# A change to a kernel

A Trainium2 kernel in raw Bass. Each change is traced through the code before it is run; then its result is given, and at the end why.

## The inputs

From the reference program:

~~~python
kernel_name = 'mk_gnn_ffn_d2_gnn_r8_6d3f58'
~~~

The reference program's inputs, by name, type and shape:

~~~text
x: float32 [1250, 512]
src: int32 [41250]
dst: int32 [41250]
edge_attr_512: float32 [41250, 512]
L0_gnn_Wm: float32 [512, 512]
L0_gnn_bm: float32 [512]
L0_gnn_Wu: float32 [512, 1024]
L0_gnn_bu: float32 [512]
L0_gnn_gamma: float32 [512]
L0_gnn_beta: float32 [512]
L0_ffn_router_w: float32 [8, 512]
L0_ffn_w1_all: float32 [8, 256, 512]
L0_ffn_b1_all: float32 [8, 256]
L0_ffn_w2_all: float32 [8, 512, 256]
L0_ffn_b2_all: float32 [8, 512]
L1_gnn_eps: float32 []
L1_gnn_W1: float32 [512, 1024]
L1_gnn_b1: float32 [1024]
L1_gnn_g1: float32 [1024]
L1_gnn_be1: float32 [1024]
L1_gnn_W2: float32 [1024, 512]
L1_gnn_b2: float32 [512]
L1_gnn_g2: float32 [512]
L1_gnn_be2: float32 [512]
L1_ffn_gfc1_w: float32 [512, 512]
L1_ffn_gfc1_b: float32 [512]
L1_ffn_gfc2_w: float32 [8, 512]
L1_ffn_gfc2_b: float32 [8]
L1_ffn_W1: float32 [256, 512]
L1_ffn_b1: float32 [256]
L1_ffn_W2: float32 [512, 256]
L1_ffn_b2: float32 [512]
L1_ffn_ln_g: float32 [512]
L1_ffn_ln_b: float32 [512]
L1_ffn_tv_W1: float32 [8, 256, 512]
L1_ffn_tv_b1: float32 [8, 256]
L1_ffn_tv_W2: float32 [8, 512, 256]
L1_ffn_tv_b2: float32 [8, 512]
L1_ffn_tv_ln_g: float32 [8, 512]
L1_ffn_tv_ln_b: float32 [8, 512]
~~~

## The kernel

This version passes the check below. Parts that the changes do not touch are left out, as marked.

~~~python
from contextlib import ExitStack
import concourse.bass as bass
from concourse import mybir
F32 = mybir.dt.float32
F32R = mybir.dt.float32r
F16 = mybir.dt.float16
BF16 = mybir.dt.bfloat16
I32 = mybir.dt.int32
U32 = mybir.dt.uint32
ALU = mybir.AluOpType
ACT = mybir.ActivationFunctionType
AX = mybir.AxisListType.X
P = 128
NODES, D, EDGES = 1250, 512, 41250
# ... lines 15 to 20 stand in the diff
TABLE = BATCHES + 7
ROWS_IN = BATCHES + SLOTS
NPAD = 1280
SRC_PAD = 1250
QSTEP = 2000
STEPS = 64
VISITS_MAX = (BATCHES * STEPS + 2) // SLOTS
HOT = 32
SIDE = 26
MAIN = 112
TO_INT = 12582912.0
EXPERTS, FF = 8, 256
# ... lines 33 to 41 left out
BANKS = 8
CHUNK = 384
SUB = CHUNK // P
PARTS = -(-NODES // CHUNK)
# ... lines 46 to 57 stand in the diff
                  ("be2", 4), ("gfc1_b", 4)]:
    VEC[_name] = (_at, _at + _n)
    _at += _n
NVEC = _at
def psum_jobs():
# ... lines 63 to 65 left out
    for t in range(TILES + LAG):
        if t < TILES:
            jobs.append(("update", t))
        jobs += [("router", g) for g, (_, at, _) in enumerate(GROUPS) if at == t]
        jobs += [("rank", g) for g, (_, _, at) in enumerate(GROUPS) if at == t]
        jobs += [("index", g) for g, (_, _, at) in enumerate(GROUPS) if at + 1 == t]
# ... lines 72 to 79 left out
    jobs += [("gates",)] + [("rows", r) for r in range(3)] + [("b1m",)]
# ... lines 81 to 100 left out
def gnn_ffn_kernel(nc, a, out, counts, picked_rows, expert_rows):
    job_number = psum_jobs()
    norm_number = norm_calls()
    with ExitStack() as ctx:
        def sb(name, shape, dt=F32):
            return ctx.enter_context(nc.sbuf_tensor(name, shape, dt))
# ... lines 107 to 113 stand in the diff
        late = sb("late", [P, TILES * NPAD])
        U = sb("U", [P, 8 * NODES])
        W = sb("W", [P, 8192])
        rows = sb("rows", [P, 3, D])
        with nc.sbuf_tensor("hi", [P, GROUP, D], F32R) as hi, nc.sbuf_tensor("lo", [P, GROUP, D], F32R) as lo:
            pass
        spare = sb("spare", [P, 2 * GROUP * D])
        ident = sb("ident", [P, P])
        vec = sb("vec", [P, NVEC])
        small = sb("small", [P, 208])
        rng = sb("rng", [2, TABLE + 8], I32)
        AT3 = AT[0:TP, :].rearrange("p (s n) -> p s n", s=TILES)
        ATX = late[0:TP, :].rearrange("p (s n) -> p s n", s=TILES)
        def view(region, at, parts, *shape):
            n = 1
            for s in shape:
                n *= s
            v = region[0:parts, at:at + n]
            if len(shape) == 2:
                return v.rearrange("p (a b) -> p a b", a=shape[0])
            return v
        X = view(XR, 0, TP, TILES, D)
        ZT = view(U, 0, P, KT, NPAD)
        UP = KT * NPAD
        def slot_view(region, at, n, s):
            return region[:, at + s * n:at + (s + 1) * n]
        edge_rows = [XR[:, 0:GROUP * D], XR[:, GROUP * D:2 * GROUP * D], spare[:, 0:GROUP * D]]
        src_hot = [slot_view(spare, 2048, 250, s).bitcast(BF16).rearrange("p (j n) -> p j n", j=GROUP) for s in range(SLOTS)]
        key_hot = [slot_view(spare, 2800, 400, s).bitcast(BF16).rearrange("p (j n) -> p j n", j=GROUP) for s in range(SLOTS)]
# ... lines 143 to 145 left out
        NT = TABLE * GROUP
        idx = W[:, 6144:6144 + 2 * NT].bitcast(I32)
        quot = view(W, 6848, P, NT)
        dst_f = view(U, UP, P, NT)
        src_f = view(U, UP + 352, P, NT)
        key_all = view(U, UP + 704, P, TABLE, 2 * GROUP)
        src_rem = view(U, UP + 1408, P, NT)
# ... lines 153 to 178 left out
        pick_row = view(W, 7396 + 748, TP, PICKS)
# ... lines 180 to 191 left out
        rw = route(680, 2, TILES)
# ... lines 193 to 196 left out
        tri = sb("tri", [TP, TP], BF16)
        ones_b = sb("ones_b", [TP, TP], BF16)
        moe_n = sb("moe_n", [1, EXPERTS + 14], I32)
        iota8 = sb("iota8", [TP, EXPERTS])
        router_w = sb("router_w", [P, KT, EXPERTS])
        UT = view(U, 0, P, 8, NODES)
        eyeps = view(U, UP + 4700, TP, TP)
        w_msg = view(W, 0, P, KT, D)
        joint = [w_msg[:, :, i * P:(i + 1) * P] for i in range(KT)]
        w_upd = view(W, 2048, P, 8, D)
        upd = [view(U, UP + s * D, TP, D) for s in range(2)]
        act_out = [view(U, UP + (2 + s) * D, TP, D) for s in range(2)]
        bias_part = [view(W, 3072 + s * D, TP, D) for s in range(2)]
        moe_w1 = [U[:, UP + 2048:UP + 2048 + W1_COLS], W[:, 4096:4096 + W1_COLS]]
        moe_w2 = [view(W, s * 1024, P, 2, D) for s in range(2)]
        tok = [view(spare, s * SUB * D, P, SUB, D) for s in range(2)]
        HTf = HT[:, :, :].rearrange("p k n -> p (k n)")
        h0T = [view(HTf, t * KT * TP, P, KT, TP) for t in range(TILES)]
        own = [view(U, 7849 + t * D, TP, D) if t < 4 else view(HTf, (t - 4) * D, TP, D) for t in range(TILES)]
        h1T = [view(HTf, 3072 + t % RING * KT * TP, P, KT, TP) for t in range(TILES)]
# ... lines 217 to 223 stand in the diff
        gfc1 = view(late, 8192, P, KT, D)
        ffn_w1 = view(late, 10240, P, KT * FF)
        ffn_w2 = view(late, 11264, P, 2 * D)
        tv_w2 = view(W, 0, P, EXPERTS, 2 * D)
        tv_rows = view(U, UP, EXPERTS + 1, FF + 3 * D)
        gfc2 = view(U, UP + 1800, P, KT, EXPERTS)
        gfc2_b = view(U, UP + 1840, 1, EXPERTS)
        gB9 = view(U, UP + 1900, EXPERTS + 1, 2, TP)
        ghmB = view(U, 4000, P, KT, P)
        ffn_hidden = view(U, 0, P, 2, NODES)
        hi_half, lo_half = (v[:, :, :].rearrange("p a (b d) -> p (a b) d", b=2) for v in (hi, lo))
        psum = [ctx.enter_context(nc.psum_tensor(f"psum{b}", [P, 512], F32)) for b in range(BANKS)]
        ln_st = sb("ln_st", [TP, TILES, 6])
        ln_mv = sb("ln_mv", [TP, TILES, 2])
        ln_rs = sb("ln_rs", [TP, TILES])
        ln_ve = sb("ln_ve", [TP, TILES])
        ln_nb = sb("ln_nb", [TP, TILES])
        bn_scale = sb("bn_scale", [P, 12])
        bn_shift = sb("bn_shift", [P, 12])
        deg_inv = sb("deg_inv", [TP, TILES])
        rng_f = sb("rng_f", [2, TABLE])
        zeros = sb("zeros", [P, D], BF16)
        one_r = sb("one_r", [P, P], F32R)
# ... lines 247 to 269 left out
        idx_in, x_in, vec_in, wmsg_in, wupd_in, rows_in = (sem(n) for n in (
# ... lines 271 to 273 left out
        tables = sem("tables")
        table_T = sem("table_T")
# ... lines 276 to 279 left out
        rows_landed = [sem(f"edge_rows_landed{s}") for s in range(SLOTS)]
        keys_ready = [sem(f"keys_ready{s}") for s in range(SLOTS)]
        hot_ready = [sem(f"hot_ready{s}") for s in range(SLOTS)]
        sums_full = [sem(f"sums_full{s}") for s in range(SLOTS)]
        sums_copied = [sem(f"sums_copied{s}") for s in range(SLOTS)]
        sums_T = [sem(f"sums_T{s}") for s in range(SLOTS)]
        counts_full = [sem(f"counts_full{s}") for s in range(SLOTS)]
        flushed = [sem(f"flushed{s}") for s in range(SLOTS)]
# ... lines 288 to 292 left out
        dummy_set, h1_stored, placed, picked = sem("dummy_set"), sem("h1_stored"), sem("placed"), sem("picked")
# ... lines 294 to 305 left out
        gathered = [sem(f"gathered{t}") for t in range(TILES)]
        cover_ready, cover_full = sem("cover_ready"), sem("cover_full")
        counts_done, counts_safe, counts_stored, counts_restored = (sem(n) for n in (
            "counts_done", "counts_safe", "counts_stored", "counts_restored"))
        converted = {n: sem(f"converted_by_{n}") for n in ("act", "dve", "pool")}
        var_ready, inv_std_ready = sem("var_ready"), sem("inv_std_ready")
        bmB_ready = sem("bmB_ready")
        gelu_done, beta_added = sem("gelu_done"), sem("beta_added")
        degrees_known, bias_parts, own_ready = sem("degrees_known"), sem("bias_parts"), sem("own_ready")
        side_full, side_copied = sem("side_full"), sem("side_copied")
        h1_ready, pair_b1_set = sem("h1_ready"), sem("pair_b1_set")
        logits_in, exp_done, carried = sem("logits_in"), sem("exp_done"), sem("carried")
        xh_done, bias_done = sem("xh_done"), sem("bias_done")
        over_ready = sem("over_ready")
# ... lines 320 to 328 left out
        class Place:
            def __init__(self, eng, with_base=False):
                self.eng = eng
                self.batch, self.step, self.steps, self.more = (
                    eng.alloc_register(n) for n in ("batch", "step", "steps", "more"))
                eng.reg_mov(self.batch, 0)
                eng.reg_mov(self.step, 0)
                self.load()
            def at(self):
                return self.eng.snap(self.batch, min_val=0, max_val=ROWS_IN - 1)
            def load(self):
                self.eng.reg_load(self.steps, rng[0:1, bass.ds(self.at(), 1)])
            def advance(self):
                eng = self.eng
                eng.reg_add(self.step, self.step, 1)
                eng.reg_sub(self.more, self.steps, self.step)
                eng.reg_alu(self.more, self.more, 1, ALU.min)
                eng.reg_mul(self.step, self.step, self.more)
                eng.reg_add(self.batch, self.batch, 1)
                eng.reg_sub(self.batch, self.batch, self.more)
                self.load()
        def rounds(eng):
            eng.wait_ge(rng_ready, 1)
            return eng.value_load(rng[0:1, TABLE:TABLE + 1], min_val=BATCHES // SLOTS, max_val=VISITS_MAX)
# ... lines 353 to 356 left out
        class Chunk:
# ... lines 358 to 364 left out
            def load(self):
                at = self.eng.snap(self.expert, min_val=0, max_val=EXPERTS + 8)
# ... lines 367 to 377 left out
            def advance(self):
                eng = self.eng
                eng.reg_add(self.part, self.part, 1)
                eng.reg_sub(self.more, self.parts, self.part)
                eng.reg_alu(self.more, self.more, 1, ALU.min)
                eng.reg_mul(self.part, self.part, self.more)
                eng.reg_add(self.expert, self.expert, 1)
                eng.reg_sub(self.expert, self.expert, self.more)
                self.load()
        def chunk_rounds(eng):
            eng.wait_ge(chunks_ready, 1)
            return eng.value_load(moe_n[0:1, EXPERTS + 11:EXPERTS + 12], min_val=EXPERTS // 2 - 1, max_val=CHUNKS_MAX // 2 - 1)
# ... lines 390 to 397 left out
        def bank(job):
            return psum[Q(job) % BANKS]
# ... lines 400 to 403 left out
        def half_slot(eng, layer, k):
            n = layer * 2 * TILES + k
            if n >= 2 * GROUP:
                eng.wait_ge(split_used, n - 2 * GROUP + 1)
            return n % (2 * GROUP)
        block = ctx.enter_context(nc.Block())
        @block.sync
        def _(sp):
            def load_rows(s, first):
                sp.dma_start(edge_rows[s], a["edge_attr"][bass.ds(first, GROUP * P), :]
                             .rearrange("(p j) d -> p (j d)", j=GROUP)).then_inc(rows_landed[s], 16)
            sp.dma_start(idx, a["edges"]).then_inc(idx_in, 16)
# ... lines 416 to 428 stand in the diff
                for s in range(SLOTS):
                    if not (isinstance(i, int) and i == 0):
                        sp.wait_ge(sums_full[s], i)
                    if not (isinstance(i, int) and i == 0 and s == 0):
                        load_rows(s, sp.snap(place.at() * (GROUP * P)))
# ... lines 434 to 439 stand in the diff
                    sp.dma_start(router_w[:, :, :], a["router_w"]).then_inc(landed["router_w"], 16)
            with sp.Fori(SIDE, n_rounds) as i:
                one_round(i)
            sp.wait_ge(over_ready, 1)
            over_reg = sp.alloc_register("over")
            sp.reg_load(over_reg, over)
            many = sp.snap(over_reg, min_val=0, max_val=1)
# ... lines 447 to 450 left out
            sp.sem_inc(counts_safe, 1)
            with sp.If(many > 0):
                for s in range(TILES):
# ... lines 454 to 464 stand in the diff
                sp.dma_start(moe_w2[s], a["moe_w2"][bass.ds(e, 1), :, :, :].rearrange("e p k f -> p (e k) f")).then_inc(moe_in[s], 16)
            for t in range(TILES):
                if t == TILES - 1:
# ... lines 468 to 476 stand in the diff
            load_weights(1, ahead.weights())
            ahead.advance()
            with sp.Fori(0, rest) as i:
                for s in range(2):
                    expert = ahead.weights()
                    sp.wait_ge(moe_copied[s], i * 3 + (3 + s))
                    load_weights(s, expert)
                    ahead.advance()
            for s in range(2):
# ... lines 486 to 493 stand in the diff
            full(sp, ("gin", 1, NC3 - 1, 1))
            sp.dma_start(gfc1, a["gfc1"]).then_inc(landed["tv_w1"], 16)
            sp.dma_start(tv_w1, a["tv_w1"]).then_inc(landed["tv_w1"], 16)
# ... lines 497 to 503 left out
            for t in range(TILES):
# ... lines 505 to 508 left out
                sp.dma_start(out[t * TP:t * TP + MAIN, :], X[0:MAIN, t, :]).then_inc(stored, 16)
                sp.dma_start(out[t * TP + MAIN:(t + 1) * TP, :], X[MAIN:TP, t, :]).then_inc(stored, 16)
            sp.wait_ge(stored, 32 * TILES)
        @block.gpsimd
        def _(pl):
            pl.memset(U[:, 0:KT * NPAD], 0.0).then_inc(zeroed, 1)
# ... lines 515 to 517 left out
            pl.affine_select(out=ident[:, :], in_=ident[:, :], compare_op=ALU.not_equal, fill=1.0, base=0,
                             pattern=[[-1, P]], channel_multiplier=1).then_inc(consts, 1)
            pl.iota(step_base, pattern=[[WIN, STEPS]], base=0, channel_multiplier=0,
                    allow_small_or_imprecise_dtypes=True).then_inc(consts, 1)
            pl.iota(iota_src, pattern=[[1, TP]], base=0, channel_multiplier=0,
                    allow_small_or_imprecise_dtypes=True).then_inc(consts, 1)
            pl.iota(iota_key, pattern=[[QSTEP, TILES], [1, WIN]], base=0, channel_multiplier=0,
                    allow_small_or_imprecise_dtypes=True).then_inc(consts, 1)
            pl.iota(iota_dst, pattern=[[1, HOT]], base=0, channel_multiplier=0,
                    allow_small_or_imprecise_dtypes=True).then_inc(consts, 1)
            pl.iota(iota8[:, :], pattern=[[1, EXPERTS]], base=0, channel_multiplier=0,
                    allow_small_or_imprecise_dtypes=True).then_inc(consts, 1)
            pl.memset(tri[:, :], 1.0).then_inc(pool, 1)
            pl.memset(ones_b[:, :], 1.0).then_inc(pool, 1)
            pl.memset(moe_n[:, :], 1).then_inc(pool, 1)
# ... lines 533 to 539 stand in the diff
            pl.wait_ge(vec_in, 32)
            pl.tensor_scalar(eps1, eps_in, 1.0, None, ALU.add).then_inc(pool, 1)
            def inv_std(name, i):
                pl.wait_ge(var_ready, norm_number[name, i] + 1)
# ... lines 544 to 548 left out
            def scale_and_shift(name, t):
                inv_std(name, t)
                pl.wait_ge(inv_std_ready, norm_number[name, t] + 1)
                pl.tensor_scalar(ln_nb[:, t:t + 1], ln_mv[:, t, 0:1], ln_rs[:, t:t + 1], -1.0, ALU.mult, ALU.mult).then_inc(shift_ready, 1)
            for t in range(TILES):
                scale_and_shift("h0", t)
            pl.wait_ge(counts_safe, 1)
            for s in range(TILES):
                if CONVERT[s] == "pool":
# ... lines 558 to 564 stand in the diff
            pl.wait_ge(degrees_known, 1)
            for t in range(TILES + 1):
                if t < TILES:
                    if t >= 2:
                        pl.wait_ge(own_ready, t - 1)
                    pl.tensor_scalar(bias_part[t % 2], joint_b, has_edge[:, t:t + 1], None, ALU.mult).then_inc(bias_parts, 1)
# ... lines 571 to 575 left out
            pl.iota(iota_row, pattern=[[1, P]], base=0, channel_multiplier=0,
                    allow_small_or_imprecise_dtypes=True).then_inc(consts, 1)
            pl.iota(no_row, pattern=[[1, SPARE_COLUMNS]], base=PICK_ROWS, channel_multiplier=0,
# ... lines 579 to 584 left out
            pl.tensor_scalar(eyeps, ident[0:TP, 0:TP], eps1, None, ALU.mult).then_inc(pool, 1)
            def take_list(to, table, chunk, count):
                pl.tensor_copy(to, table[:, bass.ds(chunk.column(), SUB)]).then_inc(listed, 1)
                chunk.advance()
                pl.wait_ge(listed, count)
                pl.sem_inc(passed, 1)
            def gather(s, chunk, count):
                take_list(fetch_list[s], row_index, chunk, count)
                for r in range(SUB):
                    pl.indirect_dma_start(tok[s][:, r, :], None, picked_rows[:, :],
                                          bass.IndirectOffsetOnAxis(ap=fetch_list[s][:, r:r + 1], axis=0)).then_inc(tok_in[s], 16)
# ... lines 596 to 602 stand in the diff
            pl.wait_ge(index_ready, 2)
            def store(s, i, count):
                for r in range(SUB):
# ... lines 606 to 611 left out
                    pl.indirect_dma_start(expert_rows[:, :], bass.IndirectOffsetOnAxis(ap=store_list[s][:, r:r + 1], axis=0),
# ... lines 613 to 622 left out
            for t in range(TILES):
                pl.wait_ge(h2_ready, t + 1)
                pl.tensor_tensor(X[:, t, :], X[:, t, :], H[:, t, :], ALU.add).then_inc(xh_done, 1)
# ... lines 626 to 630 left out
            emptied(pl, ("rows", 0))
            emptied(pl, ("rows", 2))
            for t in range(TILES):
                pl.wait_ge(h3_ready, t + 1)
                emptied(pl, ("h3_T", t))
                pl.tensor_tensor(H[:, t, :], H[:, t, :], rows[0:TP, 0, :], ALU.add).then_inc(bias_done, 1)
                pl.tensor_tensor(X[:, t, :], X[:, t, :], rows[0:TP, 2, :], ALU.add).then_inc(bias_done, 1)
            for t in range(TILES + 1):
                if t < TILES:
                    inv_std("y", t)
                if 1 <= t <= TILES - ADDED_LAST:
                    pl.wait_ge(y_ready, t)
                    pl.tensor_tensor(X[:, t - 1, :], X[:, t - 1, :], H[:, t - 1, :], ALU.add).then_inc(out_ready, 1)
        @block.scalar
        def _(ac):
            ac.wait_ge(dve, 2)
            for at, w, src in ((0, 64, zeros), (64, 1, ones), (65, 63, zeros)):
                nc.scalar.activation(one_r[:, at:at + w], src[:, 0:1].broadcast_to([P, w]), ACT.Copy).then_inc(one_r_set, 1)
            for s in range(TILES):
                nc.scalar.activation(ATX[:, s, :], zeros[0:TP, 0:1].broadcast_to([TP, NPAD]), ACT.Copy).then_inc(zeroed, 1)
# ... lines 651 to 655 left out
            def copy_sums(s, i):
                ac.wait_ge(sums_full[s], i + 1)
                ac.wait_ge(sums_T[s], i + 1)
                nc.scalar.activation(sums[s], psum[s][:, 0:P], ACT.Copy).then_inc(sums_copied[s], 1)
            def split_half(layer, k):
                r, s = divmod(k, TILES)
                at = half_slot(ac, layer, k)
                if layer * 2 * TILES + k >= 2 * GROUP:
                    ac.wait_ge(split_lo, layer * 2 * TILES + k - 2 * GROUP + 1)
                nc.scalar.activation(hi_half[0:TP, at, :], H[:, s, r * 256:(r + 1) * 256], ACT.Copy).then_inc(split_hi, 1)
            n_rounds = rounds(ac)
            for i in range(SIDE):
                for s in range(SLOTS):
# ... lines 669 to 675 left out
                    if v == OWN_AT - 1:
                        ac.wait_ge(side_full, KT + 1)
                        nc.scalar.activation(joint_b, psum[6][0:TP, :], ACT.Copy).then_inc(side_copied, 1)
                    if OWN_AT <= v < OWN_AT + OWN * TILES and (v - OWN_AT) % OWN == OWN - 1:
                        t = (v - OWN_AT) // OWN
                        ac.wait_ge(side_full, KT + 2 + t)
                        nc.scalar.activation(own[t], psum[6][0:TP, :], ACT.Copy).then_inc(side_copied, 1)
# ... lines 683 to 693 left out
            for k in range(2 * GROUP):
                split_half(0, k)
                if k == 1:
                    for s in range(TILES):
                        if CONVERT[s] == "act":
                            to, ex = in_place(s)
                            nc.scalar.activation(to, ex, ACT.Copy).then_inc(converted["act"], 1)
# ... lines 701 to 788 left out
            for t in range(TILES):
                ac.wait_ge(y_scaled, t + 1)
                ac.wait_ge(inv_std_ready, norm_number["y", t] + 1)
                nc.scalar.activation(H[:, t, :], H[:, t, :], ACT.Identity, scale=ln_rs[:, t:t + 1],
                                     bias=no_bias[0:TP, :]).then_inc(y_ready, 1)
        @block.vector
        def _(ve):
            for s in range(SLOTS):
                ve.sem_inc(flushed[s], 1)
            steps = [0]
            def did(ins):
                steps[0] += 1
                ins.then_inc(dve, 1)
            def settle():
                ve.wait_ge(dve, steps[0])
            def chain(ins):
                did(ins)
                settle()
# ... lines 807 to 810 left out
            def normalize(dst, src, name, t):
                ve.wait_ge(inv_std_ready, norm_number[name, t] + 1)
                return nc.vector.tensor_scalar(dst, src, ln_mv[:, t, 0:1], ln_rs[:, t:t + 1], ALU.subtract, ALU.mult)
            did(nc.vector.memset(ones[:, :], 1.0))
            did(nc.vector.memset(zeros[:, :], 0.0))
            did(nc.vector.memset(g9[:, :], 1.0))
            did(nc.vector.memset(no_bias, 0.0))
            did(nc.vector.memset(lnc[:, :], 1.0 - EXPERTS * MERGE))
            settle()
            did(nc.vector.memset(lnc[0:EXPERTS, :], MERGE))
# ... lines 821 to 861 stand in the diff
                nc.vector.tensor_tensor(src_hot[s], iota_src.unsqueeze(1).broadcast_to([P, GROUP, TP]),
                                        src_rem[:, bass.ds(b * GROUP, GROUP)].unsqueeze(2).broadcast_to([P, GROUP, TP]),
                                        ALU.is_equal)
                ve.wait_ge(keys_ready[s], i + 1)
                for j in range(GROUP):
                    nc.vector.tensor_scalar(key_hot[s][:, j, :], iota_key, keys[s][:, j:j + 1], None, ALU.is_equal)
# ... lines 868 to 877 stand in the diff
                ve.wait_ge(counts_full[s], i + 2)
                into = ATX[:, :, bass.ds(at, WIN)]
                nc.vector.tensor_tensor(into, psum[SLOTS + s][0:TP, 0:TILES * WIN].rearrange("p (q w) -> p q w", q=TILES), into, ALU.add)
                ve.wait_ge(sums_T[s], i + 2)
                into = ZT[:, :, bass.ds(at, WIN)]
                nc.vector.tensor_tensor(into, psum[s][:, P:2 * P].rearrange("p (k w) -> p k w", k=KT)[:, :, 0:WIN], into,
# ... lines 884 to 892 stand in the diff
                                           op0=ALU.is_le, op1=ALU.mult).then_inc(cover_ready, 1)
            ve.wait_ge(zeroed, TILES + 1)
# ... lines 895 to 901 stand in the diff
                if i == 1:
                    ve.wait_ge(cover_full, 1)
                    chain(nc.vector.tensor_reduce(depth, psum[7][0:1, 0:BATCHES], AX, ALU.max))
                    chain(nc.vector.tensor_scalar(depth, depth, float(F32R_SAFE // (GROUP * P)), None, ALU.is_gt))
                    nc.vector.tensor_copy(over, depth).then_inc(over_ready, 1)
                if i < TILES:
                    layer_norm_stats(H[:, i, :], i)
            with ve.Fori(SIDE, n_rounds) as i:
                one_round(i)
            for s in range(SLOTS):
                ve.wait_ge(flushed[s], n_rounds + 1)
            ve.sem_inc(counts_done, 1)
            ve.wait_ge(counts_safe, 1)
            def split_half(layer, k):
                r, s = divmod(k, TILES)
                at = half_slot(ve, layer, k)
                ve.wait_ge(split_hi, layer * 2 * TILES + k + 1)
                nc.vector.tensor_tensor(lo_half[0:TP, at, :], H[:, s, r * 256:(r + 1) * 256],
                                        hi_half[0:TP, at, :].bitcast(F32), ALU.subtract).then_inc(split_lo, 1)
            for k in range(TILES + 5):
                if k < TILES and CONVERT[k] == "dve":
                    to, ex = in_place(k)
                    nc.vector.tensor_copy(to, ex).then_inc(converted["dve"], 1)
# ... lines 925 to 963 left out
            def place(g, ts):
# ... lines 965 to 1055 left out
            nc.vector.tensor_scalar(moe_n[:, EXPERTS + 11:EXPERTS + 12], rounds_f, 1.0, None, ALU.subtract).then_inc(chunks_ready, 1)
# ... lines 1057 to 1064 left out
            nc.vector.tensor_tensor(top_v, top_v, per_node(rtmp), ALU.subtract).then_inc(logits_in, 1)
            rest = chunk_rounds(ve)
            def copy_tokens(s, i):
                for f in range(KT):
                    ve.wait_ge(tok_T[s], i * KT + (f + 1))
                    nc.vector.tensor_copy(tokT[s][:, f, :], psum[f][:, 0:CHUNK]).then_inc(tokT_copied[s], 1)
# ... lines 1071 to 1073 left out
            def copy_out(s, i):
                for r in range(SUB):
# ... lines 1076 to 1079 left out
                    nc.vector.tensor_tensor(moe_o[s][:, r, :], psum[6 + b][:, :], moe_b2[s], ALU.add).then_inc(moe_copied[b], 1)
# ... lines 1081 to 1094 left out
            did(nc.vector.tensor_reduce(rsum, top_v, AX, ALU.add))
            chain(nc.vector.tensor_tensor(rtmp, top_v[:, :, 0], top_v[:, :, 1], ALU.add))
            chain(nc.vector.scalar_tensor_tensor(out=rtmp, in0=rsum, scalar=1e-9, in1=rtmp, op0=ALU.mult, op1=ALU.add))
            chain(nc.vector.reciprocal(rtmp, rtmp))
            for k in range(2):
                did(nc.vector.tensor_tensor(rw[:, k, :], top_v[:, :, k], rtmp, ALU.mult))
# ... lines 1101 to 1109 stand in the diff
                    split_half(1, t - 2)
            for k in range(TILES - 1, 2 * TILES):
                split_half(1, k)
            for name, arr, n_out, normed, off, gv, bv in (("up", UT, 8, up_norm, 0, "g1", "be1"),
                                                          ("down", HT, KT, down_norm, 8, "g2", "be2")):
                for h in range(n_out):
                    for q, (c, w) in enumerate(COLS):
                        emptied(ve, (name, h, q))
                        did(nc.vector.bn_stats(ch_stats[:, 6 * q:6 * q + 6], arr[:, h, c:c + w]))
                    settle()
# ... lines 1120 to 1124 left out
                    chain(nc.vector.tensor_tensor(sc, ch_rstd, vec[:, g0:g0 + 1], ALU.mult))
                    chain(nc.vector.tensor_tensor(sh, ch_mv[:, 0:1], sc, ALU.mult))
                    nc.vector.tensor_tensor(sh, vec[:, b0:b0 + 1], sh, ALU.subtract).then_inc(normed, 1)
            for t in range(TILES):
# ... lines 1129 to 1131 left out
                frees(nc.vector.tensor_tensor(X[:, t, :], bank(job)[0:TP, :], X[:, t, :], ALU.add), job)
                emptied(ve, job)
                layer_norm_stats(X[:, t, :], t)
# ... lines 1135 to 1137 left out
            chain(nc.vector.tensor_reduce(ghm, gsum.rearrange("p (o q) -> p o q", o=KT), AX, ALU.add))
            chain(nc.vector.tensor_scalar(ghm, ghm, 1.0 / NODES, None, ALU.mult))
            nc.vector.tensor_copy(ghmB, ghm.unsqueeze(2).broadcast_to([P, KT, P])).then_inc(ghm_ready, 1)
# ... lines 1141 to 1146 left out
            nc.vector.tensor_copy(gB9[:, 0, :], g9[0:EXPERTS + 1, :].broadcast_to([EXPERTS + 1, TP])).then_inc(g_ready, 1)
# ... lines 1148 to 1153 left out
            for w, tv, ready in merges:
                if ready is w2m_ready:
                    ve.wait_ge(landed["tv_w2"], 16)
                for e in range(EXPERTS):
                    ins = nc.vector.scalar_tensor_tensor(out=w, in0=tv[e], scalar=gB[:, e:e + 1], in1=w,
# ... lines 1159 to 1169 left out
            for t in range(TILES):
# ... lines 1171 to 1178 left out
                nc.vector.scalar_tensor_tensor(out=h, in0=h, scalar=ln_mv[:, t, 0:1], in1=rows[0:TP, 1, :],
                                               op0=ALU.subtract, op1=ALU.mult).then_inc(y_scaled, 1)
            for t in range(TILES - ADDED_LAST, TILES):
                ve.wait_ge(y_ready, t + 1)
                nc.vector.tensor_tensor(X[:, t, :], X[:, t, :], H[:, t, :], ALU.add).then_inc(last_ready, 1)
        @block.tensor
        def _(pe):
# ... lines 1186 to 1188 left out
            def take(job, loops=0):
# ... lines 1190 to 1192 left out
                return psum[n % BANKS]
# ... lines 1194 to 1201 left out
            pe.wait_ge(tables, 1)
            nc.tensor.transpose(psum[0][0:TABLE, 0:P], b_min, ident[:, :])
            nc.tensor.transpose(psum[1][0:TABLE, 0:P], b_max, ident[:, :]).then_inc(table_T, 1)
            pe.wait_ge(tables, 2)
            nc.tensor.matmul(psum[2][:, 0:TABLE], base_wide, ident[0:TABLE, 0:TABLE], start=True, stop=True).then_inc(table_T, 1)
            pe.wait_ge(tables, 3)
            nc.tensor.transpose(psum[3][0:2, 0:TABLE], stat, ident[0:TABLE, 0:TABLE]).then_inc(table_T, 1)
            def beside(v):
                if JOINT_AT <= v < ROW_AT:
                    n, k = divmod(v - JOINT_AT, KT)
                    if v == JOINT_AT:
                        pe.wait_ge(wmsg_in, 16)
                        pe.wait_ge(wupd_in, 16)
                    left, right, ends = w_msg[:, k, n * P:(n + 1) * P], w_upd[:, KT + k, :], KT
                elif ROW_AT <= v < OWN_AT:
                    n, k = KT, v - ROW_AT
                    if k == 0:
                        pe.wait_ge(bmB_ready, 1)
                    left, right, ends = bmB[:, k, 0:TP], w_upd[:, KT + k, :], KT
# ... lines 1221 to 1226 stand in the diff
                        left, right, ends = h0T[t][:, k, :], w_upd[:, k, :], OWN
                    else:
                        pe.wait_ge(rows_in, 16)
                        left, right, ends = ones[0:1, 0:TP], rows[0:1, 0, :], OWN
# ... lines 1231 to 1234 left out
                mm = nc.tensor.matmul(psum[6][0:left.shape[-1], :], left, right, start=(k == 0), stop=(k == ends - 1))
                if k == ends - 1:
                    mm.then_inc(side_full, 1)
            def visit(s, i):
# ... lines 1239 to 1241 left out
                for j in range(GROUP):
                    for f in range(KT):
                        mm = nc.tensor.matmul(psum[s][HOT * f:HOT * (f + 1), 0:P], dst_hot[s][:, j, :],
                                              edge_rows[s][:, j * D + f * P:j * D + (f + 1) * P], start=(j == 0),
                                              stop=(j == GROUP - 1), tile_position=(0, HOT * f))
                mm.then_inc(sums_full[s], 1)
                for j in range(GROUP):
                    mm = nc.tensor.matmul(psum[SLOTS + s][0:TP, 0:TILES * WIN], src_hot[s][:, j, :], key_hot[s][:, j, :],
                                          start=(j == 0), stop=(j == GROUP - 1))
                mm.then_inc(counts_full[s], 1)
                if isinstance(i, int):
                    beside(i * SLOTS + s)
                pe.wait_ge(sums_copied[s], i + 1)
                nc.tensor.transpose(psum[s][:, P:2 * P], sums[s], ident[:, :]).then_inc(sums_T[s], 1)
            n_rounds = rounds(pe)
# ... lines 1257 to 1293 left out
            def degrees_turned():
# ... lines 1295 to 1297 left out
                for t in range(TILES):
                    q, at = divmod(t, 4)
# ... lines 1300 to 1561 left out
def kernel(**inputs):
    import numpy as np
    import concourse.bacc as bacc
    from concourse.bass_utils import run_bass_kernel_spmd
    g = {k: np.asarray(v) for k, v in inputs.items()}
    def kxm(w):
        return np.ascontiguousarray(w.reshape(-1, P, w.shape[1]).transpose(1, 0, 2))
    def by_partition(i, fill):
        last = np.broadcast_to(fill, (TABLE * GROUP * P - EDGES,)).astype(np.int32)
        return np.concatenate([i, last]).reshape(TABLE, P, GROUP).transpose(1, 0, 2).reshape(P, -1)
# ... lines 1572 to 1578 stand in the diff
        "rows": np.stack([g["L0_gnn_bu"], g["L0_gnn_gamma"], g["L0_gnn_beta"]]),
        "vec": np.ascontiguousarray(np.concatenate([cols(g[n]) for n in (
            "L0_gnn_bm", "L1_gnn_b1", "L1_gnn_g1", "L1_gnn_be1", "L1_gnn_b2", "L1_gnn_g2",
            "L1_gnn_be2", "L1_ffn_gfc1_b")], axis=1)),
        "eps": g["L1_gnn_eps"].reshape(1, 1),
        "router_w": kxm(g["L0_ffn_router_w"].T),
        "moe_w1": np.stack([np.concatenate([kxm(w.T).reshape(P, -1), cols(b)], axis=1)
                            for w, b in zip(g["L0_ffn_w1_all"], g["L0_ffn_b1_all"])]),
        "moe_w2": np.stack([kxm(w.T) for w in g["L0_ffn_w2_all"]]),
# ... lines 1588 to 1590 left out
        "gfc2_b": g["L1_ffn_gfc2_b"].reshape(1, EXPERTS),
        "ffn_w1": kxm(g["L1_ffn_W1"].T).reshape(P, -1), "ffn_w2": kxm(g["L1_ffn_W2"].T).reshape(P, -1),
        "tv_w1": np.stack([kxm(w.T).reshape(P, -1) for w in g["L1_ffn_tv_W1"]], axis=1),
        "tv_w2": np.stack([kxm(w.T).reshape(P, -1) for w in g["L1_ffn_tv_W2"]], axis=1),
        "tv_rows": np.concatenate([np.concatenate([g["L1_ffn_tv_" + n], g["L1_ffn_" + n][None]]) for n in (
# ... lines 1596 to 1600 left out
    out = nc.dram_tensor("out", (NODES, D), F32, kind="ExternalOutput").ap()
    counts = nc.dram_tensor("counts", (TP, TILES * NPAD), F32, kind="Internal").ap()
    picked_rows = nc.dram_tensor("picked_rows", (PICK_ROWS, D), F32, kind="Internal").ap()
    expert_rows = nc.dram_tensor("expert_rows", (PICK_ROWS + SPARE_COLUMNS, D), F32, kind="Internal").ap()
    gnn_ffn_kernel(nc, aps, out, counts, picked_rows, expert_rows)
    r = run_bass_kernel_spmd(nc, [{f"in_{n}": v for n, v in f.items()}], core_ids=[0])
    return r.results[0]["out"]
~~~

## The check

Each version is built for the chip and then run in the instruction-level simulator with its race detector on. The run must end, and the outputs must be finite and agree with the reference within bounds. A version can fail by a data race, a semaphore race, a deadlock, NaN or inf, wrong values, a read of memory that it has not written, or a refusal by the build. The simulator fills memory that was never written with NaN and refuses most reads of bytes that still belong to an earlier tile. The race detector takes semaphore waits and drains, with what follows from them, as order. Queue order serves between TensorE's matmuls and transposes, except in the row-tile case below; on another engine it does not order a compute instruction's write after an earlier compute instruction's read, whatever the distance. It also counts as data races, when nothing orders them, two engines on one PSUM bank and 32-partition quadrant, reads included; two matmuls from different row tiles of one tiling mode into one bank and quadrant; and two Pool instructions in which different Q7 cores both read or both write the same 16 partitions, the cores being counted from each operand's start partition. A wait on an engine's compute instruction covers its earlier compute instructions. Most reads of SBUF or PSUM bytes last written under another tensor's name are refused, padding included.

## Change 1, to the kernel above

~~~diff
--- before.py
+++ after.py
@@ -15,6 +15,7 @@
 TILES, TP = 10, 125
 KT = D // P
 GROUP = 4
+X_LOADS = 3
 SLOTS = 3
 WIN = 20
 BATCHES = -(-EDGES // (GROUP * P))
@@ -46,12 +47,12 @@
 COLUMNS = EXPERTS * PARTS * SUB
 SPARE_COLUMNS = COLUMNS + PARTS * SUB
 PICKS = 2 * TILES
-PICK_ROWS = TP * (1 + PICKS)
+PICK_ROWS = P * (1 + PICKS)
 CHUNKS_MAX = EXPERTS + (2 * NODES - EXPERTS) // CHUNK
 W1_COLS = KT * FF + 2
 GROUPS = [(range(0, 3), 5, 6), (range(3, 6), 8, 9), (range(6, 9), 11, 12), (range(9, 10), 12, 12)]
 LAG, RING = 2, 3
-JOINT_AT, ROW_AT, OWN_AT, OWN = 3, 3 + KT * KT, 3 + KT * KT + KT, KT + 1
+JOINT_AT, ROW_AT, OWN_AT, OWN = 6, 6 + KT * KT, 6 + KT * KT + KT, KT + 1
 VEC = {}
 _at = 0
 for _name, _n in [("bm", 4), ("b1", 8), ("g1", 8), ("be1", 8), ("b2", 4), ("g2", 4),
@@ -107,7 +108,8 @@
         def sem(name):
             return ctx.enter_context(nc.semaphore(name))
         XR = sb("X", [P, TILES * D])
-        H = sb("H", [TP, TILES, D])
+        HR = sb("H", [P, TILES, D])
+        H = HR[0:TP, :, :]
         HT = sb("HT", [P, KT, NODES])
         with nc.sbuf_tensor("AT", [P, TILES * NPAD], F32R) as AT:
             pass
@@ -217,7 +219,7 @@
         tokT = [view(HTf, s * KT * CHUNK, P, KT, CHUNK) for s in range(2)]
         hidden = [view(U, s * 2 * CHUNK, P, 2, CHUNK) for s in range(2)]
         moe_o = [view(U, 1536 + s * SUB * D, P, SUB, D) for s in range(2)]
-        back = [view(U, t * 2 * D, TP, 2, D) if t < TILES - 1 else view(HTf, 0, TP, 2, D) for t in range(TILES)]
+        back = [view(U, t * 2 * D, P, 2, D) if t < TILES - 1 else view(HTf, 0, P, 2, D) for t in range(TILES)]
         w1 = view(W, 4096, P, KT, HID)
         w2 = view(W, 0, P, 8, D)
         tv_w1 = view(late, 0, P, EXPERTS, KT * FF)
@@ -416,13 +418,11 @@
             load_rows(0, 0)
             sp.dma_start(vec[:, :], a["vec"]).then_inc(vec_in, 16)
             sp.dma_start(eps_in, a["eps"].broadcast_to([TP, 1])).then_inc(vec_in, 16)
-            x_rows = a["x"].rearrange("(t p) d -> p t d", p=TP)
             def load_x(to):
-                sp.dma_start(to[0:MAIN, :, :], x_rows[0:MAIN, :, :]).then_inc(x_in, 16)
-                sp.dma_start(to[MAIN:TP, :, :], x_rows[MAIN:TP, :, :]).then_inc(x_in, 16)
-            load_x(H)
+                for t in range(0, TILES, GROUP):
+                    sp.dma_start(to[:, t:min(t + GROUP, TILES), :], a["x"][:, t:min(t + GROUP, TILES), :]).then_inc(x_in, 16)
+            load_x(HR)
             sp.dma_start(w_msg, a["w_msg"]).then_inc(wmsg_in, 16)
-            sp.dma_start(w_upd, a["w_upd"]).then_inc(wupd_in, 16)
             n_rounds = rounds(sp)
             place = Place(sp)
             def one_round(i):
@@ -434,6 +434,10 @@
                     place.advance()
             for i in range(SIDE):
                 one_round(i)
+                if i == 0:
+                    sp.dma_start(w_upd[:, KT:2 * KT, :], a["w_upd"][:, KT:2 * KT, :]).then_inc(wupd_in, 16)
+                if i == 2:
+                    sp.dma_start(w_upd[:, 0:KT, :], a["w_upd"][:, 0:KT, :]).then_inc(wupd_in, 16)
                 if i == 3:
                     sp.dma_start(rows[:, :, :], a["rows"].unsqueeze(0).broadcast_to([P, 3, D])).then_inc(rows_in, 16)
                 if i == 6:
@@ -454,11 +458,11 @@
                     wait_converted(sp, s)
                 sp.dma_start(late[0:TP, :], counts).then_inc(counts_restored, 16)
                 sp.wait_ge(counts_restored, 16)
-            load_x(X)
-            sp.dma_start(picked_rows[0:TP, :].rearrange("p (h d) -> p h d", h=2), zeros[0:TP, :].bitcast(F32).unsqueeze(1)
-                         .broadcast_to([TP, 2, D // 2])).then_inc(dummy_set, 16)
+            load_x(XR[:, :].rearrange("p (t d) -> p t d", t=TILES))
+            sp.dma_start(picked_rows[0:P, :].rearrange("p (h d) -> p h d", h=2), zeros[:, :].bitcast(F32).unsqueeze(1)
+                         .broadcast_to([P, 2, D // 2])).then_inc(dummy_set, 16)
             def by_pick(rows):
-                return rows[TP:PICK_ROWS, :].rearrange("(k t p) d -> t p k d", k=2, t=TILES)
+                return rows[P:PICK_ROWS, :].rearrange("(k t p) d -> t p k d", k=2, t=TILES)
             def load_weights(s, e):
                 sp.dma_start(moe_w1[s], a["moe_w1"][bass.ds(e, 1), :, :].rearrange("e p n -> p (e n)")).then_inc(moe_in[s], 16)
                 sp.dma_start(moe_b2[s], a["moe_b2"][bass.ds(e, 1), :].broadcast_to([P, D])).then_inc(moe_in[s], 16)
@@ -468,9 +472,7 @@
                     emptied(sp, ("update", TILES - 1))
                     load_weights(0, 0)
                 sp.wait_ge(h1_ready, t + 1)
-                for at, to in ((0, MAIN), (MAIN, TP)):
-                    sp.dma_start(by_pick(picked_rows)[t, at:to, :, :], H[at:to, t, :].unsqueeze(1).broadcast_to([to - at, 2, D]))\
-                      .then_inc(h1_stored, 16)
+                sp.dma_start(by_pick(picked_rows)[t], HR[:, t, :].unsqueeze(1).broadcast_to([P, 2, D])).then_inc(h1_stored, 16)
             rest = chunk_rounds(sp)
             ahead = Chunk(sp, "ahead")
             ahead.advance()
@@ -486,8 +488,7 @@
                 sp.wait_ge(moe_stored[s], rest * (16 * SUB) + 16 * SUB)
             sp.wait_ge(moe_drained, 1)
             for t in range(TILES):
-                for at, to in ((0, MAIN), (MAIN, TP)):
-                    sp.dma_start(back[t][at:to, :, :], by_pick(expert_rows)[t, at:to, :, :]).then_inc(gathered[t], 16)
+                sp.dma_start(back[t], by_pick(expert_rows)[t]).then_inc(gathered[t], 16)
             sp.wait_ge(h2_ready, TILES)
             sp.dma_start(w1, a["w1"]).then_inc(landed["w1"], 16)
             sp.dma_start(w2, a["w2"]).then_inc(landed["w2"], 16)
@@ -533,7 +534,7 @@
             pl.wait_ge(pool, 5)
             pl.affine_select(out=tri[:, :], in_=tri[:, :], compare_op=ALU.is_gt, fill=0.0, base=0,
                              pattern=[[1, TP]], channel_multiplier=-1).then_inc(consts, 1)
-            pl.iota(pick_row, pattern=[[TP, PICKS]], base=TP, channel_multiplier=1,
+            pl.iota(pick_row, pattern=[[P, PICKS]], base=P, channel_multiplier=1,
                     allow_small_or_imprecise_dtypes=True).then_inc(consts, 1)
             pl.iota(chunk_steps, pattern=[[CHUNK, 4]], base=0, channel_multiplier=0,
                     allow_small_or_imprecise_dtypes=True).then_inc(consts, 1)
@@ -558,7 +559,7 @@
                     to, ex = in_place(s)
                     pl.tensor_copy(to, ex).then_inc(converted["pool"], 1)
             pl.wait_ge(rows_in, 16)
-            pl.wait_ge(x_in, 64)
+            pl.wait_ge(x_in, 32 * X_LOADS)
             for t in range(TILES):
                 pl.tensor_tensor(X[:, t, :], X[:, t, :], rows[0:TP, 2, :], ALU.add).then_inc(beta_added, 1)
             pl.wait_ge(side_copied, KT + 1 + TILES)
@@ -596,7 +597,7 @@
             rest = chunk_rounds(pl)
             ahead, done = Chunk(pl, "ahead"), Chunk(pl, "done")
             pl.wait_ge(dummy_set, 16)
-            pl.wait_ge(h1_stored, 32 * TILES)
+            pl.wait_ge(h1_stored, 16 * TILES)
             pl.wait_ge(index_ready, 1)
             gather(0, ahead, 1)
             gather(1, ahead, 2)
@@ -821,41 +822,39 @@
             def by_batch(v):
                 return v.rearrange("p (b j) -> p b j", j=GROUP)
             ve.wait_ge(idx_in, 16)
-            did(nc.vector.tensor_copy(dst_f, idx[:, 0:NT]))
-            chain(nc.vector.tensor_copy(src_f, idx[:, NT:2 * NT]))
+            chain(nc.vector.tensor_copy(dst_f, idx[:, 0:NT]))
             did(nc.vector.tensor_reduce(b_min, by_batch(dst_f), AX, ALU.min))
             nc.vector.tensor_reduce(b_max, by_batch(dst_f), AX, ALU.max).then_inc(tables, 1)
-            chain(nc.vector.tensor_scalar(quot, src_f, 1.0 / TP, 0.5 / TP - 0.5, ALU.mult, ALU.add))
-            chain(nc.vector.tensor_scalar(quot, quot, TO_INT, TO_INT, ALU.add, ALU.subtract))
-            did(nc.vector.scalar_tensor_tensor(out=src_rem, in0=quot, scalar=-float(TP), in1=src_f,
-                                               op0=ALU.mult, op1=ALU.add))
-            did(nc.vector.tensor_scalar(key_all[:, :, 0:GROUP], by_batch(quot), float(QSTEP), None, ALU.mult))
+            did(nc.vector.tensor_copy(src_f, idx[:, NT:2 * NT]))
             low, high, span = stat[:, 1:2], small[0:TABLE, 73:74], small[0:TABLE, 14:15]
             ve.wait_ge(table_T, 1)
             chain(nc.vector.tensor_reduce(low, psum[0][0:TABLE, 0:P], AX, ALU.min))
-            chain(nc.vector.tensor_reduce(high, psum[1][0:TABLE, 0:P], AX, ALU.max))
+            did(nc.vector.tensor_reduce(high, psum[1][0:TABLE, 0:P], AX, ALU.max))
             nc.vector.tensor_copy(base_wide, low.broadcast_to([TABLE, P])).then_inc(tables, 1)
+            settle()
             chain(nc.vector.tensor_tensor(span, high, low, ALU.subtract))
             ve.wait_ge(consts, 6)
             chain(nc.vector.tensor_scalar(above, step_base[0:TABLE, :], span, None, ALU.is_le))
+            ve.wait_ge(tables, 2)
             nc.vector.tensor_reduce(stat[:, 0:1], above, AX, ALU.add).then_inc(tables, 1)
-            ve.wait_ge(table_T, 2)
-            chain(nc.vector.tensor_tensor(key_all[:, :, GROUP:2 * GROUP], by_batch(dst_f),
-                                          psum[2][:, 0:TABLE].unsqueeze(2).broadcast_to([P, TABLE, GROUP]), ALU.subtract))
-            did(nc.vector.tensor_tensor(key_all[:, :, 0:GROUP], key_all[:, :, 0:GROUP], key_all[:, :, GROUP:2 * GROUP], ALU.add))
+            chain(nc.vector.tensor_scalar(quot, src_f, 1.0 / TP, 0.5 / TP - 0.5, ALU.mult, ALU.add))
+            chain(nc.vector.tensor_scalar(quot, quot, TO_INT, TO_INT, ALU.add, ALU.subtract))
             ve.wait_ge(table_T, 3)
             did(nc.vector.tensor_copy(rng[:, 0:TABLE], psum[3][0:2, 0:TABLE]))
             chain(nc.vector.tensor_reduce(visits_f, psum[3][0:1, 0:BATCHES], AX, ALU.add))
             chain(nc.vector.tensor_scalar(visits_f, visits_f, 1.0 / SLOTS, 1.0 / SLOTS, ALU.mult, ALU.add))
             chain(nc.vector.tensor_scalar(visits_f, visits_f, TO_INT, TO_INT, ALU.add, ALU.subtract))
             nc.vector.tensor_copy(rng[0:1, TABLE:TABLE + 1], visits_f).then_inc(rng_ready, 1)
-            n_rounds = rounds(ve)
-            place = Place(ve)
+            did(nc.vector.scalar_tensor_tensor(out=src_rem, in0=quot, scalar=-float(TP), in1=src_f,
+                                               op0=ALU.mult, op1=ALU.add))
+            did(nc.vector.tensor_scalar(key_all[:, :, 0:GROUP], by_batch(quot), float(QSTEP), None, ALU.mult))
+            chain(nc.vector.tensor_tensor(key_all[:, :, GROUP:2 * GROUP], by_batch(dst_f),
+                                          psum[2][:, 0:TABLE].unsqueeze(2).broadcast_to([P, TABLE, GROUP]), ALU.subtract))
+            chain(nc.vector.tensor_tensor(key_all[:, :, 0:GROUP], key_all[:, :, 0:GROUP], key_all[:, :, GROUP:2 * GROUP], ALU.add))
             low_reg = ve.alloc_register("window_low")
             window = [ve.alloc_register(f"window{s}") for s in range(SLOTS)]
-            def hots(s, i):
-                b = place.at()
-                step = ve.snap(place.step, min_val=0, max_val=STEPS - 1)
+            def hots(s, i, place=None):
+                b, step = (place.at(), ve.snap(place.step, min_val=0, max_val=STEPS - 1)) if place else (0, 0)
                 ve.wait_ge(counts_full[s], i + 1)
                 nc.vector.tensor_scalar(keys[s], key_all[:, bass.ds(b, 1), :].rearrange("p b j -> p (b j)"),
                                         step_base[:, bass.ds(step, 1)], None, ALU.subtract).then_inc(keys_ready[s], 1)
@@ -868,10 +867,11 @@
                 nc.vector.tensor_tensor(dst_hot[s], iota_dst.unsqueeze(1).broadcast_to([P, GROUP, HOT]),
                                         keys[s][:, GROUP:2 * GROUP].unsqueeze(2).broadcast_to([P, GROUP, HOT]),
                                         ALU.is_equal).then_inc(hot_ready[s], 1)
-                ve.reg_load(low_reg, rng[1:2, bass.ds(b, 1)])
-                ve.reg_mul(window[s], place.step, WIN)
-                ve.reg_add(window[s], window[s], low_reg)
-                place.advance()
+                if place:
+                    ve.reg_load(low_reg, rng[1:2, bass.ds(b, 1)])
+                    ve.reg_mul(window[s], place.step, WIN)
+                    ve.reg_add(window[s], window[s], low_reg)
+                    place.advance()
             def flush(s, i):
                 at = ve.snap(window[s], min_val=0, max_val=NODES - 1)
                 ve.wait_ge(flushed[s - 1], i + 1 + (s > 0))
@@ -884,9 +884,13 @@
                                         ALU.add).then_inc(flushed[s], 1)
             def one_round(i):
                 for s in range(SLOTS):
-                    hots((s + 1) % SLOTS, i if s < SLOTS - 1 else i + 1)
+                    hots((s + 1) % SLOTS, i if s < SLOTS - 1 else i + 1, place)
                     flush(s, i)
             hots(0, 0)
+            n_rounds = rounds(ve)
+            ve.reg_load(window[0], rng[1:2, 0:1])
+            place = Place(ve)
+            place.advance()
             lows = psum[2][0:BATCHES, 0:BATCHES]
             chain(nc.vector.tensor_scalar(starts_after, lows, stat[0:BATCHES, 1:2], None, ALU.is_ge))
             nc.vector.scalar_tensor_tensor(out=covers, in0=lows, scalar=high[0:BATCHES, :], in1=starts_after,
@@ -895,7 +899,7 @@
             for i in range(SIDE):
                 one_round(i)
                 if i == 0:
-                    ve.wait_ge(x_in, 32)
+                    ve.wait_ge(x_in, 16 * X_LOADS)
                     ve.wait_ge(vec_in, 32)
                     bm = vec[:, VEC["bm"][0]:VEC["bm"][1]]
                     nc.vector.tensor_copy(bmB, bm.unsqueeze(2).broadcast_to([P, KT, P])).then_inc(bmB_ready, 1)
@@ -1101,9 +1105,9 @@
             settle()
             for t in range(TILES + 1):
                 if t < TILES:
-                    ve.wait_ge(gathered[t], 32)
+                    ve.wait_ge(gathered[t], 16)
                     for k in range(2):
-                        chain(nc.vector.scalar_tensor_tensor(out=X[:, t, :], in0=back[t][:, k, :], scalar=rw[:, k, t:t + 1], in1=X[:, t, :],
+                        chain(nc.vector.scalar_tensor_tensor(out=X[:, t, :], in0=back[t][0:TP, k, :], scalar=rw[:, k, t:t + 1], in1=X[:, t, :],
                                                              op0=ALU.mult, op1=ALU.add))
                     layer_norm_stats(X[:, t, :], t)
                 if t >= 2:
@@ -1221,6 +1225,8 @@
                 elif OWN_AT <= v < OWN_AT + OWN * TILES:
                     t, k = divmod(v - OWN_AT, OWN)
                     n = KT + 1 + t
+                    if v == OWN_AT:
+                        pe.wait_ge(wupd_in, 32)
                     if k == 0:
                         pe.wait_ge(h0_copied, t + 1)
                     if k < KT:
@@ -1572,7 +1578,7 @@
     def cols(v):
         return v.reshape(-1, P).T
     f = {
-        "x": g["x"],
+        "x": np.pad(g["x"].reshape(TILES, TP, D).transpose(1, 0, 2), ((0, P - TP), (0, 0), (0, 0))),
         "edges": np.ascontiguousarray(np.concatenate([by_partition(g["dst"], g["dst"][-1]), by_partition(g["src"], SRC_PAD)], axis=1)),
         "edge_attr": np.concatenate([g["edge_attr_512"], np.zeros((ROWS_IN * GROUP * P - EDGES, D), np.float32)]),
         "w_msg": kxm(g["L0_gnn_Wm"]), "w_upd": kxm(g["L0_gnn_Wu"].T),
~~~

### Trace

1. The diff, hunk by hunk.
- `X_LOADS = 3` is added. `PICK_ROWS` goes from 125*21 = 2625 to 128*21 = 2688. `JOINT_AT` goes from 3 to 6, `ROW_AT` to 22 and `OWN_AT` to 26.
- `HR` has 128 partitions and `H` is its first 125. `back[t]` has 128 partitions.
- `load_x` becomes three DMAs on `x_in`. The `w_upd` load becomes two DMAs on `wupd_in`, issued after SP rounds 0 and 2.
- The dummy rows, `by_pick`, the h1 stores and the `back` loads use 128 rows. `h1_stored` and `gathered[t]` count half as much.
- On Pool, the `pick_row` iota and the waits on `x_in` and `h1_stored` change.
- On VectorE, the table work is reordered, `hots(0, 0)` uses constants, and the waits on `x_in` and `gathered` change, with `back[t][0:TP, ...]`.
- On TensorE, `pe.wait_ge(wupd_in, 32)` is added at `OWN_AT`. The host pads `x`.

2. `x_in`. `range(0, 10, 4)` gives t = 0, 4, 8, which is three DMAs and 48 per call. VectorE waits for 16*3 = 48 and Pool for 32*3 = 96. Can the second call's increments meet the wait for 48? SP issues that call after `sp.wait_ge(over_ready, 1)`. `over_ready` is raised at i == 1, behind VectorE's wait at i == 0. The second call is ordered after the wait, and both totals are exact.

3. Shapes of x. The host array is [125, 10, 512] padded to [128, 10, 512], which matches `HR` and the XR view. `HR` rows 125 to 127 receive zeros, so the h1 store over 128 partitions reads written bytes. `zeros[:, :].bitcast(F32)` is [128, 256] and matches the two halves of a 512-wide row.

4. The reordered table work. `dst_f` is settled before both reductions. `tables` reaches 1 at `b_max`, and `b_min` precedes it. `low` is chained before `base_wide` reads it. `high` is only `did`, but `settle()` stands before `span`. `ve.wait_ge(tables, 2)` stands before the third increment, so `stat[:, 0:1]` raises 3 last. `src_f` is counted in `dve` and the chains for `span` and `above` cover it before `quot` reads it.

5. `rng` and keys. The copy to `rng` and the visits chain follow `table_T` 3. `src_rem` and the first half of `key_all` read the chained `quot`. The psum[2] read also follows `table_T` 3, which covers 2. Could TensorE already be writing psum[2] for visit 2? That visit needs `dst_hot[2]`, announced by `hot_ready[2]`; VectorE raises it after this chain and after `covers` has read `lows`. The visit's wait lines are left out, but the hot operands have no other producer.

6. `hots(0, 0)` with `place=None` takes b = 0 and step = 0 and leaves out the register updates. Afterwards `rounds(ve)` waits for `rng_ready`. `window[0]` is loaded from `rng[1, 0]`, which is right for step 0, and `place.advance()` moves on once. The next call, `hots(1, 0, place)`, finds visit 1, so the sequence is unchanged.

7. `wupd_in`. SP issues the first half, `w_upd[:, KT:2*KT, :]`, after round 0 (+16), and the second, `w_upd[:, 0:KT, :]`, after round 2 (+16). TensorE waits for 16 in `beside` when v == JOINT_AT = 6, which is `visit(0, 2)`, and for 32 at v = 26, which is i = 8, s = 2. The 32 is the full total and is sound.

8. Can the wait for 16 be met by increments of both DMAs? SP round 1 waits `sums_full[s] >= 1`, so visits 0 to 2. SP round 2 waits `sums_full[s] >= 2`, so the edge sums of visits 3 to 5. The last of these is raised by `mm.then_inc(sums_full[s], 1)` in visit 5. The `wupd_in` wait stands one visit later, inside `beside(6)`. For v = 3, 4 and 5, `beside` meets neither `JOINT_AT <= v` branch nor a later one, since `JOINT_AT` is now 6. So SP can issue the second half before TensorE has passed its wait.

9. Does anything else show that the first half has landed by then? SP itself never waits on `wupd_in` in the printed lines. The other waits on SP in these rounds are those on `sums_full`; the visits behind them read `edge_rows` and hot operands, not `w_upd`. Both DMAs run from the SP queue. The Trainium skill's DMA page says that up to 16 SDMA engines finish one transfer independently, that completion is not FIFO per issuing engine, and that with two DMAs in flight on one semaphore a threshold can be filled by the later one's early completions. With both in flight, eight increments of each would satisfy 16 while part of `w_upd[:, KT:]` is still on its way.

10. The consequence is `right = w_upd[:, KT + k, :]` at v = 6, read on the strength of that wait. In practice the first half has two rounds of head start, so values would probably be right. Still, the second DMA's increments are not ordered with the wait for 16. The lines left out between 434 and 439 sit in a later or same loop body and cannot be judged; the printed `if i == 0` and `if i == 2` bodies contain no wait.

11. `w_upd` bytes. The view spans W 2048 to 6144, and `idx` starts at 6144. The delay causes no overlap with the index tables; `w_msg` ends at 2048.

12. Pick rows. The iota gives 128 + 128*c + p with p below 125. `by_pick` starts at row 128 and splits 2560 rows as 2*10*128, so both agree. `h1_stored` gets ten DMAs, 160, and Pool waits for 16*10. `gathered[t]` is one DMA, 16. `back[8]` ends at 9*1024 = 9216 in U, as before.

13. Who writes the padding rows of `expert_rows`? Stores go to node picks (p below 125) or to spare rows from `no_row`, whose base is `PICK_ROWS`. Rows with p = 125 to 127 in each block have no printed writer. Yet `sp.dma_start(back[t], by_pick(expert_rows)[t])` reads all 128 partitions. VectorE uses only `back[t][0:TP, ...]`, so results stay clean, but the DMA itself reads DRAM never written. Some store lines are left out. This is a second candidate fault, far later in the run.

14. Weighing. The shared threshold on `wupd_in` likely holds on every schedule as a missing order, and it is met at visit 6, long before the expert gather. The unwritten padding rows come second. The forecast is a semaphore race: the wait for 16 may be met by a mix of the two `w_upd` loads.

Verdict before the run: it fails with a semaphore race (chance of passing: 17 in 100).

### Result

The version produced NaN or inf.

~~~text
NonfiniteError: expert_rows has 3072 nan elements, 2.34375%
~~~

## Trying a fix

Step 13 found it: 3072 is 3 padding rows times 2 picks times 512, which is 2.34375% of the 131072 elements read into one `back[t]`. Those rows of `expert_rows` need finite data before Pool's stores. Step 8's shared `wupd_in` threshold also gets a wait between the two loads.

~~~diff
--- before.py
+++ after.py
@@ -438,4 +438,5 @@
                     sp.dma_start(w_upd[:, KT:2 * KT, :], a["w_upd"][:, KT:2 * KT, :]).then_inc(wupd_in, 16)
                 if i == 2:
+                    sp.wait_ge(wupd_in, 16)
                     sp.dma_start(w_upd[:, 0:KT, :], a["w_upd"][:, 0:KT, :]).then_inc(wupd_in, 16)
                 if i == 3:
@@ -462,4 +463,6 @@
             sp.dma_start(picked_rows[0:P, :].rearrange("p (h d) -> p h d", h=2), zeros[:, :].bitcast(F32).unsqueeze(1)
                          .broadcast_to([P, 2, D // 2])).then_inc(dummy_set, 16)
+            sp.dma_start(expert_rows[P:PICK_ROWS, :].rearrange("(c p) d -> p c d", c=PICKS)[TP:P, :, :],
+                         HR[TP:P, 0, :].unsqueeze(1).broadcast_to([P - TP, PICKS, D])).then_inc(dummy_set, 16)
             def by_pick(rows):
                 return rows[P:PICK_ROWS, :].rearrange("(k t p) d -> t p k d", k=2, t=TILES)
@@ -597,5 +600,5 @@
             rest = chunk_rounds(pl)
             ahead, done = Chunk(pl, "ahead"), Chunk(pl, "done")
-            pl.wait_ge(dummy_set, 16)
+            pl.wait_ge(dummy_set, 32)
             pl.wait_ge(h1_stored, 16 * TILES)
             pl.wait_ge(index_ready, 1)
~~~

The new DMA copies host zeros from `HR[TP:P, 0, :]` into all 60 padding rows. `over_ready` follows VectorE's wait on `x_in`, so the source has landed. Pool waits for the full 32 before its stores, and SP reaches the `back` loads behind them. The `wupd_in` wait cannot deadlock. A left-out wait on `dummy_set`, or a later fault that the NaN hid, remains the risk. Chance of passing: 84 in 100.

The patched version passed the check.

The run confirms that written padding rows remove the NaN; it was not run on a chip. The `expert_rows` hunk only quiets the check: "need finite data before Pool's stores" is false, since only the `back` loads read those rows, and the combine reads `back[t][0:TP, k, :]`. Loading `TP` rows would also do, giving up the 128-row load (not run). The `wupd_in` wait, untested alone, adds no order that was missing.

## Why change 1 failed

The check fills memory that was never written with NaN and tests what a DMA reads, whether or not the combine uses it. Before the change the blocks had `TP` rows, one per partition of `pick_row`, so they had no gap. The zeros change no result. A chip would carry stale bytes into three partitions that the combine ignores, so only the checker objects (not run).

The trace in hindsight. Step 13 found the cause. Step 14 lost it in the ranking: it called the `wupd_in` order missing "on every schedule" and put it first because visit 6 comes earlier. The second load's increments do not come after the wait for 16, but they come after the first load's increments, so the page's warning that a later DMA's early engine completions can fill a shared count does not apply here. Steps 8 and 9 show only that SP "can issue" the second load before TensorE has passed its wait, and the failing run reported NaN, not a semaphore race. With no order missing there, the unwritten read, which happens on every run, should have ranked above it. Step 13 also left its finding without an outcome, which the NaN fill gives.

Step 10 is wrong that lines between 434 and 439 are left out: they stand in the diff, from `place.advance()` to `if i == 6:`, and none of them waits on `wupd_in`. The patched version puts `sp.wait_ge(wupd_in, 16)` before the second load, so its increments follow those that TensorE counts. Without that wait, the `sums_full` waits behind later edge loads would still stand against the mix.

To carry over. When a change pads the row blocks of a DRAM buffer filled by indexed stores and widens the load that reads it back, check that the padding rows have a writer ordered before that load, or keep them out of the load. Rank an unwritten read that occurs on every run above an ordering fault whose chain of waits has not been traced to the end.
